# A change to a kernel

A Trainium2 kernel in Tile. Each change is traced through the code before it is run; then its result is given, and at the end why.

## The inputs

From the reference program:

~~~python
kernel_name = 'mk_flamingo_gated_d2_seqx_r4_2cfd16'
~~~

The reference program's inputs, by name, type and shape:

~~~text
x: float32 [4, 512, 512]
ctx_1024: float32 [4, 512, 256]
g_xattn: float32 [2]
g_ffn: float32 [2]
L0_xattn_Wq: float32 [128, 256]
L0_xattn_bq: float32 [128]
L0_xattn_Wk: float32 [128, 256]
L0_xattn_bk: float32 [128]
L0_ffn_Wg: float32 [8, 512, 512]
L0_ffn_Wu: float32 [8, 512, 512]
L0_ffn_Wd: float32 [8, 512, 512]
L0_ffn_Ga: float32 [2, 512, 64]
L0_ffn_Gb: float32 [2, 64, 512]
L0_ffn_Ua: float32 [2, 512, 64]
L0_ffn_Ub: float32 [2, 64, 512]
L0_ffn_Da: float32 [2, 512, 64]
L0_ffn_Db: float32 [2, 64, 512]
L0_ffn_Wr: float32 [512, 8]
L0_ffn_temperature: float32 [1]
L1_xattn_Wq: float32 [512, 512]
L1_xattn_bq: float32 [512]
L1_xattn_Wk: float32 [256, 512]
L1_xattn_bk: float32 [512]
L1_xattn_Wv: float32 [256, 512]
L1_xattn_bv: float32 [512]
L1_xattn_Wkv_dca: float32 [256, 1024]
L1_xattn_bkv_dca: float32 [1024]
L1_xattn_qn_w: float32 [32]
L1_xattn_qn_b: float32 [32]
L1_xattn_kn_w: float32 [32]
L1_xattn_kn_b: float32 [32]
L1_xattn_kn_dca_w: float32 [32]
L1_xattn_kn_dca_b: float32 [32]
L1_xattn_Wo: float32 [512, 512]
L1_xattn_bo: float32 [512]
L1_ffn_rms_weight: float32 [512]
L1_ffn_router_w: float32 [512, 8]
L1_ffn_w_gate: float32 [8, 512, 256]
L1_ffn_w_up: float32 [8, 512, 256]
L1_ffn_w_down: float32 [8, 256, 512]
L1_ffn_sw_gate: float32 [512, 256]
L1_ffn_sw_up: float32 [512, 256]
L1_ffn_sw_down: float32 [256, 512]
~~~

## The kernel

This version passes the check below. Parts that the changes do not touch are left out, as marked.

~~~python
import math
from contextlib import ExitStack
import concourse.bass as bass
import concourse.tile as tile
from concourse import mybir
from concourse.masks import make_identity
from concourse._compat import with_exitstack
FP = mybir.dt.float32
BF = mybir.dt.bfloat16
I32 = mybir.dt.int32
AF = mybir.ActivationFunctionType
ALU = mybir.AluOpType
AX = mybir.AxisListType
PSUM = bass.MemoryType.PSUM
P = 128
B, S, D = 4, 512, 512
NT = B * S // P
NC = D // P
TB = S // P
E0, F0, R0, NL0 = 8, 512, 64, 2
# ... lines 21 to 24 left out
CD = 256
H, HD, DCA = 16, 32, 16
S2 = S - DCA
E1, F1 = 8, 256
SLOTS0 = 5
SLOTS = (2 * B * S + E1 * (P - 1)) // P
ROWS = B * S + P
WIDE = D + E1
# ... lines 33 to 35 left out
R_BQ, R_BK, R_BO, R_DCA, R_G = 0, D, 2 * D, 3 * D, 5 * D
# ... lines 37 to 70 left out
):
    nc = tc.nc
    const = ctx.enter_context(tc.tile_pool(name="const", bufs=1))
    small = ctx.enter_context(tc.tile_pool(name="small", bufs=4))
    xlnp = tc.alloc_tile_pool(name="xlnp", bufs=2)
    xp = tc.alloc_tile_pool(name="x0", bufs=1)
    x_sb = xp.tile([P, NT, D], FP, tag="x", name="x0_sb")
    phase = []
    def open_psum(name, banks):
        phase[:] = [tc.alloc_tile_pool(name=name, bufs=1, space=PSUM), banks]
    def close_psum():
        phase[0].release()
    def bank(name):
        return phase[0].tile([P, 512], FP, tag="bank", bufs=phase[1], name=name)
    def two_banks(name):
        return phase[0].tile([P, 2, 512], FP, tag="two", bufs=2, name=name)
# ... lines 87 to 96 left out
    def load_ctx(pool, b):
        t = pool.tile([P, CD // P, S], FP, tag="ctx", name=f"ctx_{b}")
        load_rows(t, ctx_t[b])
        return t
# ... lines 101 to 110 left out
    before = const.tile([P, P], BF, tag="before", name="before")
# ... lines 112 to 114 left out
    table0 = tc.dram_tile([ROWS, WIDE], FP, name="table0")
    table1 = tc.dram_tile([ROWS, WIDE], FP, name="table1")
    sum0 = tc.dram_tile([ROWS, D], FP, name="sum0")
# ... lines 118 to 140 left out
        before, before, pattern=[[1, P]], compare_op=ALU.is_gt, fill=0.0, base=0, channel_multiplier=-1
# ... lines 142 to 145 left out
    for k, (first, step) in enumerate(((0, 1), (B * S, 1), (-B * S, -1))):
# ... lines 147 to 153 left out
    def rsqrt(src, shape, scale, eps):
        a = small.tile(shape, FP, tag="rs_a", name="rs_a")
        r = small.tile(shape, FP, tag="rs_r", name="rs_r")
        t = small.tile(shape, FP, tag="rs_t", name="rs_t")
        nc.vector.tensor_scalar(a, src, scale, eps, ALU.mult, ALU.add)
        nc.scalar.activation(t, a, AF.Sqrt)
        nc.vector.reciprocal(r, t)
        nc.vector.tensor_tensor(t, r, r, ALU.mult)
        nc.vector.tensor_tensor(t, t, a, ALU.mult)
        nc.vector.tensor_scalar(t, t, -0.5, 1.5, ALU.mult, ALU.add)
        nc.vector.tensor_tensor(r, r, t, ALU.mult)
        return r
    def normed_transposed(b, rms, table=None):
        st = small.tile([P, TB, 6], FP, tag="ln_st", name="ln_st")
        mv = small.tile([P, TB, 2], FP, tag="ln_mv", name="ln_mv")
# ... lines 169 to 180 left out
        for t in range(TB):
            i = b * TB + t
            xln = xlnp.tile([P, D], FP, tag="xln", name=f"xln_{i}")
# ... lines 184 to 188 left out
            tp = bank(f"xlnT_{i}").rearrange("p (c q) -> p c q", c=NC)
            for c in range(NC):
                nc.tensor.transpose(tp[:, c, :], xln[:, c * P : (c + 1) * P], ident)
            dst = xT[:, :, i * P : (i + 1) * P]
# ... lines 193 to 199 left out
    def top_two(pool, v):
        picked = []
        for k in range(2):
            m = pool.tile([P, NT], FP, tag=f"top_m{k}", name=f"top_m{k}")
            nc.vector.tensor_reduce(m, v, AX.X, ALU.max)
            sc = pool.tile([P, NT, E0], FP, tag="top_sc", name="top_sc")
            nc.vector.tensor_tensor(sc, v, over_experts(m), ALU.is_equal)
            nc.vector.tensor_tensor(sc, sc, rank, ALU.mult)
            ms = pool.tile([P, NT], FP, tag="top_ms", name="top_ms")
            nc.vector.tensor_reduce(ms, sc, AX.X, ALU.max)
            oh = pool.tile([P, NT, E0], FP, tag=f"top_oh{k}", name=f"top_oh{k}")
            nc.vector.tensor_tensor(oh, sc, over_experts(ms), ALU.is_equal)
# ... lines 212 to 215 left out
    def router_logits(wr_sb, name):
        lg = bank(name)
        for i in range(NT):
            for c in range(NC):
                nc.tensor.matmul(
                    lg[:, i * E0 : (i + 1) * E0],
# ... lines 222 to 226 left out
        return lg[:, 0 : NT * E0].rearrange("p (i e) -> p i e", e=E0)
    def places(pool, sel):
        run = pool.tile([P, NT + 1, E0], BF, tag="run", name="run")
# ... lines 230 to 232 left out
        n = (NT + 1) * E0
        pp = bank("places")[:, :n]
        for w, v, first in ((before, sel, True), (all_ones, run, False)):
            nc.tensor.matmul(
                pp, lhsT=w, rhs=v.rearrange("p i e -> p (i e)"), start=first, stop=not first
            )
        return pp.rearrange("p (i e) -> p i e", e=E0)
    def slot_parts(pool, slot, shape):
        parts = []
        for name, op, arg in (("row", ALU.bitwise_and, P - 1), ("col", ALU.arith_shift_right, 7)):
# ... lines 243 to 247 left out
            parts.append(tf)
        return parts
    def one_hots(pool, row, col, i0, first, n):
# ... lines 251 to 253 left out
        def along(v, width):
            return v.unsqueeze(2).to_broadcast([P, ni, width])
        def spread(k, width):
            return lanes[:, k : k + width].unsqueeze(1).to_broadcast([P, ni, width])
        nc.vector.tensor_tensor(hot_r, spread(0, P), along(row, P), ALU.is_equal)
        nc.vector.tensor_tensor(hot_c[:, :, 2, :], spread(first, n), along(col, n), ALU.is_equal)
# ... lines 260 to 264 left out
    def slot_rows(pool, idx, pi):
# ... lines 266 to 268 left out
        nc.vector.scalar_tensor_tensor(f, pi[:, :n], float(P), f, ALU.mult, ALU.add)
# ... lines 270 to 274 left out
    def slot_tiles(sp, tiles, table, total, width, rms):
        nf = width // P
# ... lines 277 to 285 left out
        def turn(j):
            t = tiles[j]
            tp = bank(f"gotT_{t.name}").rearrange("p (c q) -> p c q", c=NC)
            for c in range(NC):
                nc.tensor.transpose(tp[:, c, :], t.got[:, c * P : (c + 1) * P], ident)
            t.h_t = sp.tile([P, NC, P], FP, tag="h_t", bufs=2, name=f"h_t_{t.name}")
            if rms:
                w = cols_sb[:, C_RMS : C_RMS + NC].unsqueeze(2).to_broadcast([P, NC, P])
                nc.vector.tensor_tensor(t.h_t, tp, w, ALU.mult)
            else:
                nc.vector.tensor_copy(t.h_t, tp)
            t.w = t.scale(t.got[:, D:])
        def up(j):
            t = tiles[j]
            t.gate_up, t.down = t.weights()
            gu = two_banks(f"gu_{t.name}").rearrange("p k f -> p (k f)")[:, : 2 * width]
            parts = t.gate_up(0)
            n = 2 * width // len(parts)
# ... lines 304 to 312 left out
            act = sp.tile([P, width], FP, tag="slot_act", bufs=2, name=f"act_{t.name}")
            t.mid = sp.tile([P, width], FP, tag="slot_mid", bufs=2, name=f"mid_{t.name}")
            nc.scalar.activation(act, gu[:, :width], AF.Silu)
            nc.vector.tensor_tensor(t.mid, act, gu[:, width:], ALU.mult)
        def turn_mid(j):
            t = tiles[j]
            tp = bank(f"midT_{t.name}")[:, :width].rearrange("p (c q) -> p c q", c=nf)
            for f in range(nf):
                nc.tensor.transpose(tp[:, f, :], t.mid[:, f * P : (f + 1) * P], ident)
            t.mid_t = sp.tile([P, nf, P], FP, tag="mid_t", bufs=2, name=f"mid_t_{t.name}")
            nc.scalar.copy(t.mid_t, tp)
        def down(j):
            t = tiles[j]
            py = bank(f"y_{t.name}")
# ... lines 327 to 331 left out
            nc.scalar.activation(y, py, AF.Copy, scale=t.w)
# ... lines 333 to 342 left out
        turn(0)
        for j in range(n + 1):
            if j > 0:
                turn_mid(j - 1)
            if j + 1 < n:
                turn(j + 1)
            if j < n:
                up(j)
            if j > 0:
                down(j - 1)
            if j + 3 < n:
# ... lines 354 to 363 stand in the diff
    first_expert0 = load_expert0(0)
    with tc.tile_pool(name="att0", bufs=2) as wk:
        zeros = wk.tile([P, WIDE], FP, tag="zeros", bufs=1, name="zeros")
        nc.gpsimd.memset(zeros, 0.0)
        for t in (table0, table1, sum0, out):
            nc.scalar.dma_start(out=t[B * S :, :], in_=zeros[:, : t.shape[1]])
        for b in range(B):
            ctx_sb = ctxs.pop(b)
            if b + 1 < B:
                ctxs[b + 1] = load_ctx(ctxp, b + 1)
            qk = []
            for name, w, col in (("q", wq0_sb, C_BQ0), ("k", wk0_sb, C_BK0)):
                pp = bank(f"{name}0p_{b}")
                for c in range(CD // P):
                    nc.tensor.matmul(
                        pp,
                        lhsT=w[:, c, :],
                        rhs=ctx_sb[:, c, :],
                        start=(c == 0),
                        stop=(c == CD // P - 1),
                    )
                t = wk.tile([P, S], FP, tag=name, name=f"{name}0_{b}")
                nc.vector.tensor_scalar(t, pp, cols_sb[:, col : col + 1], None, ALU.add)
                qk.append(t)
            q_t, k_t = qk
            a_t = wk.tile([P, TB, S], FP, tag="a_t", name=f"a_t_{b}")
            for m in range(TB):
                pe = bank(f"e0_{b}_{m}")
                nc.tensor.matmul(
                    pe, lhsT=q_t[:, m * P : (m + 1) * P], rhs=k_t, start=True, stop=True
                )
                nm = small.tile([P, 1], FP, tag="a_nm", name="a_nm")
                nc.vector.tensor_reduce(nm, pe, AX.X, ALU.max, negate=True)
                att = wk.tile([P, S], FP, tag="att", bufs=3, name=f"att_{b}_{m}")
                sm = small.tile([P, 1], FP, tag="a_sm", name="a_sm")
                nc.scalar.activation(att, pe, AF.Exp, bias=nm, accum_out=sm)
                rs = small.tile([P, 1], FP, tag="a_rs", name="a_rs")
                nc.vector.reciprocal(rs, sm)
                nc.vector.tensor_scalar(att, att, rs, None, ALU.mult)
                tp = bank(f"attT_{b}_{m}").rearrange("p (c q) -> p c q", c=TB)
                for c in range(TB):
                    nc.tensor.transpose(tp[:, c, :], att[:, c * P : (c + 1) * P], ident)
                evacuate(a_t[:, :, m * P : (m + 1) * P], tp)
            normed_transposed(b, False)
            for t in range(TB):
                i = b * TB + t
                po = bank(f"xm_{i}")
# ... lines 411 to 418 left out
                nc.vector.scalar_tensor_tensor(
                    x_sb[:, i, :], po, tg[:, 0:1], x_sb[:, i, :], ALU.mult, ALU.add
                )
                nc.sync.dma_start(out=sum0[i * P : (i + 1) * P, :], in_=x_sb[:, i, :])
    att0.close()
    for b in range(B):
        normed_transposed(b, False, table0)
    xp.release()
    att1 = ExitStack()
    wp1 = att1.enter_context(tc.tile_pool(name="wp1", bufs=1))
    wq1_sb = wp1.tile([P, NC, D], FP, tag="wq1", name="wq1_sb")
    wk1_sb = wp1.tile([P, CD // P, D], FP, tag="wk1", name="wk1_sb")
    wv1_sb = wp1.tile([P, CD // P, D], FP, tag="wv1", name="wv1_sb")
    rows_sb = wp1.tile([P, 3 * D], FP, tag="rows", name="rows_sb")
    kd_bd = wp1.tile([P, B, NC, 4 * DCA], FP, tag="kd_bd", name="kd_bd")
    vd_bd = wp1.tile([P, B, D], FP, tag="vd_bd", name="vd_bd")
    qcols = wp1.tile([P, 4], FP, tag="qcols", name="qcols")
    ones = wp1.tile([P, HD], FP, tag="ones", name="ones")
    with tc.tile_pool(name="exp0", bufs=1) as wk:
        w0 = wk.tile([P, NT, E0], FP, tag="w0", name="w0")
        row0 = wk.tile([P, NT, E0], FP, tag="row0", name="row0")
        col0 = wk.tile([P, NT, E0], FP, tag="col0", name="col0")
        idx0 = wk.tile([P, E0, NT], I32, tag="idx0", name="idx0")
        most = wk.tile([P, 1], I32, tag="most", name="most")
        with tc.tile_pool(name="route0", bufs=1) as rp:
            def wide(name):
                return rp.tile([P, NT, E0], FP, tag=name, name=name)
            def thin(name):
                return rp.tile([P, NT], FP, tag=name, name=name)
            def shares(w, name):
                s, rs = thin(f"{name}_s"), thin(f"{name}_r")
                nc.vector.tensor_reduce(s, w, AX.X, ALU.add)
                nc.vector.tensor_scalar(rs, s, 1e-8, None, ALU.max)
                nc.vector.reciprocal(rs, rs)
                nc.vector.tensor_tensor(w, w, over_experts(rs), ALU.mult)
# ... lines 454 to 469 left out
            nc.vector.tensor_reduce(none, w0, AX.X, ALU.add)
# ... lines 471 to 473 left out
            oh1, _, oh2, _ = top_two(rp, dist)
# ... lines 475 to 481 left out
            sel = rp.tile([P, NT + 1, E0], BF, tag="sel", name="sel")
# ... lines 483 to 485 left out
            nc.scalar.dma_start(
                out=table0[: B * S, D:].rearrange("(i p) e -> p i e", p=P), in_=w0
            )
            place = places(rp, sel)
            at = wide("at")
            nc.vector.scalar_tensor_tensor(
                at, place[:, :NT, :], 1.0, sel[:, :NT, :], ALU.add, ALU.mult
            )
            nc.vector.tensor_scalar(at, at, -1.0, None, ALU.add)
            top = rp.tile([P, 1], FP, tag="top", name="top")
            nc.vector.tensor_reduce(top, place[:, NT, :], AX.X, ALU.max)
            nc.vector.tensor_copy(most, top)
            r, c = slot_parts(rp, at, [NT, E0])
            nc.vector.tensor_copy(row0, r)
            nc.vector.tensor_copy(col0, c)
        def index0(pool, e, first, n):
            hot_r, hot_c = one_hots(pool, row0[:, :, e], col0[:, :, e], 0, first, n)
            pi = bank(f"slots_{e}_{first}")[:, : 3 * n]
            for i in range(NT):
                nc.tensor.matmul(
                    pi,
                    lhsT=hot_r[:, i, :],
                    rhs=hot_c[:, i].rearrange("p z s -> p (z s)"),
                    start=(i == 0),
                    stop=(i == NT - 1),
                )
            slot_rows(pool, idx0[:, e, first : first + n], pi)
        def weights0(pool, e, tiles):
            if e < NL0:
                for w, a_t, bb, name in zip(
                    tiles, (ga_t, ua_t, da_t), (gb, ub, db), ("g", "u", "d")
                ):
                    la = pool.tile([R0, 512], FP, tag="la", bufs=2, name=f"la_{name}_{e}")
                    lb = pool.tile([R0, 512], FP, tag="lb", bufs=2, name=f"lb_{name}_{e}")
                    nc.sync.dma_start(out=la, in_=a_t[e])
                    nc.sync.dma_start(out=lb, in_=bb[e])
                    for c in range(4):
                        pl = bank(f"lora_{name}_{e}_{c}")
                        nc.tensor.matmul(
                            pl, lhsT=la[:, c * P : (c + 1) * P], rhs=lb, start=True, stop=True
                        )
                        nc.vector.tensor_tensor(w[:, c, :], w[:, c, :], pl, ALU.add)
            return tiles
        def slots0(pool, e, first, n, name, before_first):
            ready = []
            def weights(a):
                if a == 0:
                    ready.append(before_first())
                wg, wu, wd = ready[0]
                return lambda c: (wg[:, c, :], wu[:, c, :]), lambda f: wd[:, f, :]
            return [
                Slots(
                    f"{name}_{e}_{a}",
                    idx0[:, e, first + a : first + a + 1],
                    lambda a=a: weights(a),
                    lambda w: w[:, e : e + 1],
                )
                for a in range(n)
            ]
        ahead = {}
        def enter(e):
            mine = ahead.pop(e)
            if e + 1 < E0:
                ahead[e + 1] = weights0(wk, e + 1, load_expert0(e + 1))
# ... lines 550 to 555 stand in the diff
        slot_tiles(
            wk,
            [t for e in range(E0) for t in slots0(wk, e, 0, SLOTS0, "s0", lambda e=e: enter(e))],
            table0,
            sum0,
# ... lines 561 to 566 stand in the diff
        nc.sync.dma_start(out=rows_sb, in_=rows[0 : 3 * D].partition_broadcast(P))
        bq_sb = rows_sb[:, R_BQ : R_BQ + D]
        bk_sb = rows_sb[:, R_BK : R_BK + D]
        bo_sb = rows_sb[:, R_BO : R_BO + D]
        nc.gpsimd.memset(ones, 1.0)
        nc.vector.tensor_scalar(bo_sb, bo_sb, tg[:, 1:2], None, ALU.mult)
        nc.vector.tensor_scalar(
            qcols[:, 2:4], cols_sb[:, C_QW : C_QB + 1], HD**-0.5, None, ALU.mult
        )
        nc.vector.tensor_scalar(
            qcols[:, 0:2], qcols[:, 2:4], cols_sb[:, C_KW : C_KW + 1], None, ALU.mult
        )
        def heads(t):
            return t.rearrange("p (h d) -> p h d", d=HD)
        def centred(t, n, width):
            h = width // HD
            s = small.tile([P, NC * H], FP, tag="hn_s", bufs=2, name="hn_s")
            t = t.rearrange("p (h d) -> p h d", d=HD)
            nc.vector.tensor_reduce(s[:n, :h], t, AX.X, ALU.add)
            nc.vector.tensor_scalar(s[:n, :h], s[:n, :h], -1.0 / HD, None, ALU.mult)
            nc.vector.tensor_tensor(
                t, t, s[:n, :h].unsqueeze(2).to_broadcast([n, h, HD]), ALU.add
            )
        def squares(pool, raw, n, var):
            sq = pool.tile([P, D], FP, tag="sq", name="sq")
            nc.scalar.activation(sq[:n], raw, AF.Square)
            nc.vector.tensor_reduce(var, heads(sq[:n]), AX.X, ALU.add)
        def head_scaled(raw, n, r):
            nc.gpsimd.tensor_tensor(
                heads(raw), heads(raw), r.unsqueeze(2).to_broadcast([n, H, HD]), ALU.mult
            )
        def transposed(raw, n, name):
            tp = bank(name).rearrange("p (g q) -> p g q", g=NC)
            for g in range(NC):
                nc.tensor.transpose(tp[:, g, :n], raw[:, g * P : (g + 1) * P], ident[:n, :n])
            return tp
        centred(wq1_sb.rearrange("p c d -> p (c d)"), P, NC * D)
        centred(wk1_sb.rearrange("p c d -> p (c d)"), P, CD // P * D)
        centred(bq_sb, P, D)
        centred(bk_sb, P, D)
        with tc.tile_pool(name="dca", bufs=1) as dp:
            nd = B * DCA
            wd_sb = dp.tile([P, CD // P, 2 * D], FP, tag="wdca", name="wdca_sb")
            yd_sb = dp.tile([P, CD // P, nd], FP, tag="yd", name="yd_sb")
# ... lines 611 to 617 left out
            for z in range(2):
                for c in range(CD // P):
                    nc.tensor.matmul(
# ... lines 621 to 624 left out
                        stop=(c == CD // P - 1),
# ... lines 626 to 629 left out
            var = dp.tile([nd, H], FP, tag="var", name="var")
            squares(dp, kd, nd, var)
            r = rsqrt(var, [nd, H], 1.0 / HD, 1e-6)
            head_scaled(kd, nd, r)
            nc.gpsimd.memset(kd_bd, 0.0)
            tp = transposed(kd, nd, "kdT")[:, :, :nd].rearrange("p g (b k) -> p b g k", k=DCA)
            for j in range(4):
                rs = slice(j * HD, (j + 1) * HD)
                for b in range(B):
                    nc.vector.tensor_scalar(
                        kd_bd[rs, b, :, j * DCA : (j + 1) * DCA],
                        tp[rs, b],
                        cols_sb[rs, C_DW : C_DW + 1],
                        cols_sb[rs, C_DB : C_DB + 1],
# ... lines 644 to 646 left out
            pick = dp.tile([nd, B, P], FP, tag="pick", name="pick")
            nc.gpsimd.memset(pick, 1.0)
            nc.gpsimd.affine_select(
                pick.rearrange("p b q -> p (b q)"),
                pick.rearrange("p b q -> p (b q)"),
                pattern=[[-DCA, B], [0, P // DCA], [-1, DCA]],
# ... lines 653 to 659 left out
            for sign, first in ((1, 0), (-1, DCA - 1)):
                nc.gpsimd.affine_select(
                    own_head,
                    own_head,
                    pattern=[[0, NC // 2], [-64 * sign, 2], [-DCA * sign, 4], [0, HD]],
                    compare_op=ALU.is_ge,
                    fill=0.0,
                    base=first,
                    channel_multiplier=sign,
                )
            for b in range(B):
# ... lines 671 to 688 stand in the diff
    for b in range(B):
        nc.sync.dma_start(
            out=x_sb[:, b * TB : (b + 1) * TB, :],
            in_=sum0[b * S : (b + 1) * S, :].rearrange("(t p) d -> p t d", p=P),
        )
    close_psum()
    open_psum("psum1", 3)
    with tc.tile_pool(name="att1", bufs=1) as wk:
        wo1_sb = wk.tile([P, NC, D], FP, tag="wo1", name="wo1_sb")
        load_rows(wo1_sb, wo1)
        class Batch:
            pass
        batches = []
# ... lines 702 to 776 stand in the diff
            r = rsqrt(var, [P, TB, H], 1.0 / HD, 1e-6)
            eds, qs = [], []
            def turned(t):
# ... lines 780 to 786 stand in the diff
                qs.append(q)
            def last_keys(t):
                w = 4 * DCA
                pd = bank(f"d_{b}_{t}")[:, : NC * w].rearrange("p (g w) -> p g w", w=w)
                for g in range(NC):
                    nc.tensor.matmul(
                        pd[:, g, :], lhsT=qs[t][:, g, :], rhs=kd_bd[:, b, g, :], start=True, stop=True
                    )
                sd = pd.rearrange("p g (j k) -> p g j k", k=DCA)
                md = small.tile([P, NC, 4], FP, tag="d_m", name="d_m")
                rd = small.tile([P, NC, 4], FP, tag="d_r", name="d_r")
                ed = wk.tile([P, NC, 4, DCA], FP, tag="ed", bufs=4, name=f"ed_{b}_{t}")
                def over_keys(s):
                    return s.unsqueeze(3).to_broadcast([P, NC, 4, DCA])
                nc.vector.tensor_reduce(md, sd, AX.X, ALU.max)
                nc.vector.tensor_tensor(ed, sd, over_keys(md), ALU.subtract)
                nc.scalar.activation(ed, ed, AF.Exp)
                nc.vector.tensor_reduce(rd, ed, AX.X, ALU.add)
                nc.vector.reciprocal(rd, rd)
                nc.gpsimd.tensor_tensor(ed, ed, over_keys(rd), ALU.mult)
# ... lines 807 to 815 stand in the diff
                tp = bank(f"edT_{b}_{t}")[:, : 2 * P].rearrange("p (z q) -> p z q", z=2)
                for z in range(2):
# ... lines 818 to 840 stand in the diff
            nc.gpsimd.tensor_copy(wide, it.nm[g].unsqueeze(3).to_broadcast([P, TB, 4, HD]))
            tp = bank(f"nmT_{b}_{g}").rearrange("p (t q) -> p t q", t=TB)
            for t in range(TB):
                nc.tensor.transpose(tp[:, t, :], wide[:, t].rearrange("p j d -> p (j d)"), ident)
            q = it.q_t[:, g, :]
            nc.vector.scalar_tensor_tensor(
                q, tp.rearrange("p t q -> p (t q)"), 1.0 / HD, q, ALU.mult, ALU.add
            )
        def keys_of(c):
# ... lines 850 to 874 stand in the diff
            if c == 0:
                it.po = phase[0].tile([P, S], FP, tag="o", name=f"o_{b}_{g}")
            for j in range(4):
                h = g * 4 + j
                nc.tensor.matmul(
                    it.po[j * HD : (j + 1) * HD, :],
                    lhsT=it.v[:n, c, h * HD : (h + 1) * HD],
                    rhs=pt[:n, j, :],
                    start=(c == 0),
                    stop=(c == TB - 1),
# ... lines 885 to 897 stand in the diff
            nc.vector.reciprocal(rs, rs)
            nc.vector.tensor_tensor(q, q, rs, ALU.mult)
            rows_of = slice(g % 2 * 64, g % 2 * 64 + 64)
            pv = bank(f"dv_{b}_{g}")
            nc.tensor.matmul(
                pv,
                lhsT=vd_bd[rows_of, b, g * P : (g + 1) * P],
                rhs=it.pd_t[rows_of, g // 2, :],
                start=True,
                stop=True,
            )
            nc.vector.scalar_tensor_tensor(
                q, pv, cols_sb[:, C_BV + g : C_BV + g + 1], q, ALU.add, ALU.add
            )
        def output(b, t):
            it = batches[b]
            i = b * TB + t
            py = bank(f"y_{i}")
            for g in range(NC):
                nc.tensor.matmul(
                    py,
                    lhsT=it.q_t[:, g, t * P : (t + 1) * P],
                    rhs=wo1_sb[:, g, :],
# ... lines 921 to 983 stand in the diff
    for b in range(B):
        normed_transposed(b, True, table1)
    xlnp.release()
    with tc.tile_pool(name="exp1", bufs=1, side="right") as wk:
        wgu = wk.tile([P, E1, NC * 2 * F1], FP, tag="wgu", name="wgu")
        wd = wk.tile([P, E1, F1 // P * D], FP, tag="wd", name="wd")
        idx = wk.tile([P, SLOTS], I32, tag="idx", name="idx")
        owner = wk.tile([P, SLOTS], I32, tag="owner", name="owner")
        owners = wk.tile([P, SLOTS, E1], FP, tag="owners", name="owners")
        shp = tc.alloc_tile_pool(name="shared1", bufs=1, side="right")
        shared = []
        for name, src in (("swg", sg1), ("swu", su1), ("swd", sd1)):
            t = shp.tile([P, *((2, 512) if name == "swd" else (4, 256))], FP, tag=name, name=name)
            load_rows(t, src)
            shared.append(t)
# ... lines 999 to 1001 left out
        with tc.tile_pool(name="route1", bufs=1) as rp:
# ... lines 1003 to 1013 left out
            nc.vector.tensor_tensor(p2, m2, m1, ALU.subtract)
# ... lines 1015 to 1022 left out
            nc.scalar.dma_start(
                out=table1[: B * S, D:].rearrange("(i p) e -> p i e", p=P), in_=w1
            )
            cnt = rp.tile([P, E1], FP, tag="cnt", name="cnt")
            tiles = rp.tile([P, E1], I32, tag="tiles", name="tiles")
            ends = rp.tile([P, E1], FP, tag="ends", name="ends")
            base = rp.tile([P, E1], FP, tag="base", name="base")
            nc.vector.tensor_scalar(cnt, place[:, NT, :], float(P - 1), None, ALU.add)
# ... lines 1031 to 1038 left out
            nc.vector.tensor_tensor(base, ends, cnt, ALU.subtract)
            nc.vector.tensor_scalar(base, base, float(P), None, ALU.mult)
            at = rp.tile([P, NT, E1], FP, tag="at", name="at")
            nc.vector.tensor_tensor(
                at, place[:, :NT, :], base.unsqueeze(1).to_broadcast([P, NT, E1]), ALU.add
            )
            slot = rp.tile([P, 2, NT], FP, tag="slot", name="slot")
            for k, oh in enumerate((oh1, oh2)):
                nc.vector.tensor_tensor(oh, oh, at, ALU.mult)
                nc.vector.tensor_reduce(slot[:, k, :], oh, AX.X, ALU.add)
            row1, col1 = slot_parts(rp, slot, [2, NT])
            pi = bank("slots")[:, : 3 * SLOTS]
# ... lines 1051 to 1073 left out
            nc.vector.tensor_reduce(own, ge, AX.X, ALU.add)
            nc.vector.tensor_scalar(own, own, float(E1 - 1), None, ALU.min)
            nc.vector.tensor_copy(owner, own)
            nc.vector.tensor_scalar(owners[:, :, 0:1], ge[:, :, 0:1], -1.0, 1.0, ALU.mult, ALU.add)
            nc.vector.tensor_tensor(owners[:, :, 1:], ge[:, :, :-1], ge[:, :, 1:], ALU.subtract)
        def shared_up(b):
            mid = shp.tile([P, F1 // P, S], FP, tag="mid", bufs=2, name=f"mid_{b}")
            for f in range(F1 // P):
                gu = two_banks(f"gu_{b}_{f}")
                for k in range(2):
                    for c in range(NC):
                        nc.tensor.matmul(
                            gu[:, k, :],
                            lhsT=shared[k][:, c, f * P : (f + 1) * P],
                            rhs=xT[:, c, b * S : (b + 1) * S],
# ... lines 1089 to 1091 left out
                act = shp.tile([P, S], FP, tag="act", bufs=2, name=f"act_{b}_{f}")
# ... lines 1093 to 1095 left out
        def shared_down(b, mid):
            for t in range(TB):
                i = b * TB + t
                po = bank(f"po_{i}")
# ... lines 1100 to 1107 left out
                nc.vector.scalar_tensor_tensor(
                    x_sb[:, i, :], po, tg[:, 3:4], x_sb[:, i, :], ALU.mult, ALU.add
                )
                nc.sync.dma_start(out=out[i * P : (i + 1) * P, :], in_=x_sb[:, i, :])
        mids = []
        for b in range(B):
            mids.append(shared_up(b))
            if b > 0:
                shared_down(b - 1, mids[b - 1])
        shared_down(B - 1, mids[-1])
        shp.release()
        def slots1(pool, j):
            gate_up, down = (w.rearrange("p e f -> p (e f)") for w in (wgu, wd))
            def weights():
                e = nc.tensor.value_load(owner[0:1, j : j + 1], min_val=0, max_val=E1 - 1)
# ... lines 1123 to 1127 left out
            def scale(w):
                t = pool.tile([P, E1 + 1], FP, tag="wt", bufs=4, name=f"wt_{j}")
                nc.vector.tensor_tensor(t[:, :E1], w, owners[:, j, :], ALU.mult)
                nc.vector.tensor_reduce(t[:, E1:], t[:, :E1], AX.X, ALU.add)
                return t[:, E1:]
            return Slots(f"s1_{j}", idx[:, j : j + 1], weights, scale)
        with tc.tile_pool(name="slots1", bufs=1) as sp:
            slot_tiles(sp, [slots1(sp, j) for j in range(SLOTS)], table1, out, F1, True)
    close_psum()
def kernel(**inputs):
# ... lines 1138 to 1193 left out
    for name, a in arrays.items():
        a = np.ascontiguousarray(a)
        in_map[f"in_{name}"] = a
        args.append(
            nc.dram_tensor(f"in_{name}", a.shape, mybir.dt.from_np(a.dtype), kind="ExternalInput").ap()
        )
    args.append(nc.dram_tensor("out", (ROWS, D), FP, kind="ExternalOutput").ap())
# ... lines 1201 to 1204 left out
~~~

## The check

Each version is built for the chip and then run in the instruction-level simulator with its race detector on. The run must end, and the outputs must be finite and agree with the reference within bounds. A version can fail by a data race, a semaphore race, a deadlock, NaN or inf, wrong values, a read of memory that it has not written, or a refusal by the build. The simulator fills memory that was never written with NaN and refuses most reads of bytes that still belong to an earlier tile. Tile gives a tile its slot at its first write; tiles of one tag take their slots in the order in which the code first writes them, while other ready work may be reordered; a deadlock over slots is found when the kernel is built. The race detector takes semaphore waits and drains, with what follows from them, as order. Queue order serves between TensorE's matmuls and transposes, except in the row-tile case below; on another engine it does not order a compute instruction's write after an earlier compute instruction's read, whatever the distance. It also counts as data races, when nothing orders them, two engines on one PSUM bank and 32-partition quadrant, reads included; two matmuls from different row tiles of one tiling mode into one bank and quadrant; and two Pool instructions in which different Q7 cores both read or both write the same 16 partitions, the cores being counted from each operand's start partition. A wait on an engine's compute instruction covers its earlier compute instructions. Most reads of SBUF or PSUM bytes last written under another tensor's name are refused, padding included.

## Change 1, to the kernel above

~~~diff
--- before.py
+++ after.py
@@ -354,10 +354,10 @@
                 fetch(j + 3)
     ffn0 = ExitStack()
     wp0 = ffn0.enter_context(tc.tile_pool(name="wp0", bufs=2, side="right"))
-    def load_expert0(e):
+    def load_expert0(e, pool=wp0):
         tiles = []
         for name, src in (("wg", wg0), ("wu", wu0), ("wd", wd0)):
-            t = wp0.tile([P, 4, 512], FP, tag=name, name=f"{name}0_{e}")
+            t = pool.tile([P, 4, 512], FP, tag=name, name=f"{name}0_{e}")
             load_rows(t, src[e])
             tiles.append(t)
         return tiles
@@ -550,6 +550,20 @@
                 if e + 2 < E0:
                     index0(wk, e + 2, 0, SLOTS0)
             return mine
+        with tc.If(nc.values_load(most[0:1, 0:1], min_val=0, max_val=B * S) > SLOTS0 * P):
+            wpx = tc.alloc_tile_pool(name="wpx", bufs=1, side="right")
+            for e in range(E0):
+                w = weights0(wk, e, load_expert0(e, wpx))
+                index0(wk, e, SLOTS0, NT - SLOTS0)
+                slot_tiles(
+                    wk,
+                    slots0(wk, e, SLOTS0, NT - SLOTS0, "x0", lambda w=w: w),
+                    table0,
+                    sum0,
+                    F0,
+                    False,
+                )
+            wpx.release()
         index0(wk, 0, 0, SLOTS0)
         ahead[0] = weights0(wk, 0, first_expert0)
         index0(wk, 1, 0, SLOTS0)
@@ -561,6 +575,7 @@
             F0,
             False,
         )
+        ctx1 = load_ctx(wp1, 0)
         load_rows(wq1_sb, wq1)
         load_rows(wk1_sb, wk1)
         load_rows(wv1_sb, wv1)
@@ -671,18 +686,6 @@
                 pp = bank(f"vd_{b}")
                 nc.tensor.matmul(pp, lhsT=pick[:, b, :], rhs=vd, start=True, stop=True)
                 nc.vector.tensor_tensor(vd_bd[:, b, :], pp, own_head, ALU.mult)
-        with tc.If(nc.values_load(most[0:1, 0:1], min_val=0, max_val=B * S) > SLOTS0 * P):
-            for e in range(E0):
-                w = weights0(wk, e, load_expert0(e))
-                index0(wk, e, SLOTS0, NT - SLOTS0)
-                slot_tiles(
-                    wk,
-                    slots0(wk, e, SLOTS0, NT - SLOTS0, "x0", lambda w=w: w),
-                    table0,
-                    sum0,
-                    F0,
-                    False,
-                )
     ffn0.close()
     xp = ctx.enter_context(tc.tile_pool(name="x1", bufs=1, side="right"))
     x_sb = xp.tile([P, NT, D], FP, tag="x", name="x1_sb")
@@ -702,75 +705,43 @@
         for b in range(B):
             t = Batch()
             t.q_t = xT[:, :, b * S : (b + 1) * S]
-            t.nm = {}
+            t.nm, t.acc = {}, {}
             batches.append(t)
-        batches[0].ctx = load_ctx(wk, 0)
+        batches[0].ctx = ctx1
         def projections(b):
             it = batches[b]
-            ctx_sb = it.ctx
-            it.k1_t = wk.tile([P, NC, S], FP, tag="k1_t", bufs=2, name=f"k1_t_{b}")
-            it.v = wk.tile([P, TB, D], FP, tag="v", bufs=2, name=f"v_{b}")
-            var = small.tile([P, TB * H + TB], FP, tag="hn_v", bufs=2, name=f"var_{b}")
-            hv = var[:, : TB * H].rearrange("p (t h) -> p t h", h=H)
-            tv = var[:, TB * H :]
-            st = small.tile([P, TB, 6], FP, tag="ln_st", name="ln_st")
-            mv = small.tile([P, TB, 2], FP, tag="ln_mv", name="ln_mv")
-            for t in range(TB):
-                nc.vector.bn_stats(st[:, t, :], x_sb[:, b * TB + t, :])
-                nc.vector.bn_aggr(mv[:, t, :], st[:, t, :])
-            nc.vector.tensor_scalar(tv, mv[:, :, 1], float(HD), HD * (1e-5 - 1e-6), ALU.mult, ALU.add)
             def product(name, w, n, lhs):
                 pp = bank(name)
                 for c in range(n):
                     nc.tensor.matmul(
                         pp, lhsT=lhs(c), rhs=w[:, c, :], start=(c == 0), stop=(c == n - 1)
                     )
-                return pp
-            raws = []
+                    if c % 2 and c < n - 1:
+                        yield
+                done.append(pp)
+            done = []
+            st = small.tile([P, TB, 6], FP, tag="ln_st", name="ln_st")
+            mv = small.tile([P, TB, 2], FP, tag="ln_mv", name="ln_mv")
             for t in range(TB):
-                ts = slice(t * P, (t + 1) * P)
-                pk = product(f"k_{b}_{t}", wk1_sb, CD // P, lambda c: ctx_sb[:, c, ts])
-                raw = wk.tile([P, D], FP, tag="raw", bufs=4, name=f"kraw_{b}_{t}")
-                nc.vector.tensor_tensor(raw, pk, bk_sb, ALU.add)
-                squares(wk, raw, P, hv[:, t, :])
-                raws.append(raw)
-                if t % 2:
-                    yield
-            r = rsqrt(var, [P, TB * H + TB], 1.0 / HD, 1e-6)
-            rh = r[:, : TB * H].rearrange("p (t h) -> p t h", h=H)
-            rt = r[:, TB * H :]
-            for half in ((0, 1), (2, 3)):
-                for t in half:
-                    head_scaled(raws[t], P, rh[:, t, :])
-                    ts = slice(t * P, (t + 1) * P)
-                    pv = product(f"v_{b}_{t}", wv1_sb, CD // P, lambda c: ctx_sb[:, c, ts])
-                    nc.scalar.copy(it.v[:, t, :], pv)
-                yield
-                if half[0] and b + 1 < B:
-                    batches[b + 1].ctx = load_ctx(wk, b + 1)
-                for t in half:
-                    tp = transposed(raws[t], P, f"kT_{b}_{t}")
-                    nc.scalar.activation(
-                        it.k1_t[:, :, t * P : (t + 1) * P], tp, AF.Copy, bias=1.0
-                    )
-                yield
+                nc.vector.bn_stats(st[:, t, :], x_sb[:, b * TB + t, :])
+                nc.vector.bn_aggr(mv[:, t, :], st[:, t, :])
+            r = rsqrt(mv[:, :, 1], [P, TB], 1.0, 1e-5)
             for t in range(TB):
                 i = b * TB + t
                 xln = xlnp.tile([P, D], FP, tag="xln", name=f"xln_{i}")
                 nc.vector.tensor_scalar(
-                    xln, x_sb[:, i, :], mv[:, t, 0:1], rt[:, t : t + 1], ALU.subtract, ALU.mult
+                    xln, x_sb[:, i, :], mv[:, t, 0:1], r[:, t : t + 1], ALU.subtract, ALU.mult
                 )
                 tp = transposed(xln, P, f"xlnT_{i}")
                 nc.scalar.copy(it.q_t[:, :, t * P : (t + 1) * P], tp)
-                if t % 2:
-                    yield
+                yield
             var = small.tile([P, TB, H], FP, tag="hn_v", bufs=2, name=f"qvar_{b}")
             raws = []
             for t in range(TB):
                 ts = slice(t * P, (t + 1) * P)
-                pq = product(f"q_{b}_{t}", wq1_sb, NC, lambda c: it.q_t[:, c, ts])
+                yield from product(f"q_{b}_{t}", wq1_sb, NC, lambda c: it.q_t[:, c, ts])
                 raw = wk.tile([P, D], FP, tag="raw", bufs=4, name=f"qraw_{b}_{t}")
-                nc.vector.tensor_tensor(raw, pq, bq_sb, ALU.add)
+                nc.vector.tensor_tensor(raw, done.pop(), bq_sb, ALU.add)
                 squares(wk, raw, P, var[:, t, :])
                 raws.append(raw)
                 yield
@@ -780,7 +751,7 @@
                 head_scaled(raws[t], P, r[:, t, :])
                 tp = transposed(raws[t], P, f"qT_{b}_{t}")
                 q = wk.tile([P, NC, P], FP, tag="q", bufs=2, name=f"qd_{b}_{t}")
-                for dst, k in ((it.q_t[:, :, t * P : (t + 1) * P], 0), (q, 2)):
+                for dst, k in ((q, 2), (it.q_t[:, :, t * P : (t + 1) * P], 0)):
                     nc.scalar.activation(
                         dst, tp, AF.Identity, scale=qcols[:, k : k + 1], bias=qcols[:, k + 1 : k + 2]
                     )
@@ -807,9 +778,34 @@
                 eds.append(ed)
             for t in range(0, TB, 2):
                 for what in (turned, last_keys):
-                    what(t)
-                    what(t + 1)
-                    yield
+                    for k in range(2):
+                        what(t + k)
+                        yield
+            it.k1_t = wk.tile([P, NC, S], FP, tag="k1_t", bufs=2, name=f"k1_t_{b}")
+            it.v = wk.tile([P, TB, D], FP, tag="v", bufs=2, name=f"v_{b}")
+            var = small.tile([P, TB, H], FP, tag="hn_v", bufs=2, name=f"kvar_{b}")
+            raws = []
+            for t in range(TB):
+                ts = slice(t * P, (t + 1) * P)
+                yield from product(f"k_{b}_{t}", wk1_sb, CD // P, lambda c: it.ctx[:, c, ts])
+                raw = wk.tile([P, D], FP, tag="raw", bufs=4, name=f"kraw_{b}_{t}")
+                nc.vector.tensor_tensor(raw, done.pop(), bk_sb, ALU.add)
+                squares(wk, raw, P, var[:, t, :])
+                raws.append(raw)
+                yield
+            r = rsqrt(var, [P, TB, H], 1.0 / HD, 1e-6)
+            for t in range(TB):
+                head_scaled(raws[t], P, r[:, t, :])
+                ts = slice(t * P, (t + 1) * P)
+                yield from product(f"v_{b}_{t}", wv1_sb, CD // P, lambda c: it.ctx[:, c, ts])
+                nc.scalar.copy(it.v[:, t, :], done.pop())
+                yield
+            if b + 1 < B:
+                batches[b + 1].ctx = load_ctx(wp1, b + 1)
+            for t in range(TB):
+                tp = transposed(raws[t], P, f"kT_{b}_{t}")
+                nc.scalar.activation(it.k1_t[:, :, t * P : (t + 1) * P], tp, AF.Copy, bias=1.0)
+                yield
             it.pd_t = wk.tile([P, 2, S], FP, tag="pd_t", name=f"pd_t_{b}")
             for t in range(TB):
                 ef = eds[t].rearrange("p g j k -> p (g j k)")
@@ -818,23 +814,26 @@
                     nc.tensor.transpose(tp[:, z, :], ef[:, z * P : (z + 1) * P], ident)
                 nc.scalar.copy(it.pd_t[:, :, t * P : (t + 1) * P], tp)
             yield
-        def maxima(b, g, t, heads_of):
+        def four_scores(name, n, width, lhs, rhs):
+            sc = phase[0].tile([P, 4, S], FP, tag="sc", name=name)
+            for j in range(4):
+                rs = slice(j * HD, (j + 1) * HD)
+                nc.tensor.matmul(
+                    sc[:n, j, :width], lhsT=lhs(rs), rhs=rhs(rs), start=True, stop=True
+                )
+            return sc
+        def maxima(b, g, t):
             it = batches[b]
-            if t == 0 and heads_of[0] == 0:
+            if t == 0:
                 it.nm[g] = small.tile([P, TB, 4], FP, tag="s_nm", name=f"nm_{b}_{g}")
-            for j in heads_of:
-                rs = slice(j * HD, (j + 1) * HD)
-                pm = bank(f"m_{b}_{g}_{t}_{j}")
-                nc.tensor.matmul(
-                    pm[:, :S2],
-                    lhsT=it.q_t[rs, g, t * P : (t + 1) * P],
-                    rhs=it.k1_t[rs, g, :S2],
-                    start=True,
-                    stop=True,
-                )
-                nc.vector.tensor_reduce(
-                    it.nm[g][:, t, j : j + 1], pm[:, :S2], AX.X, ALU.max, negate=True
-                )
+            sc = four_scores(
+                f"m_{b}_{g}_{t}",
+                P,
+                S2,
+                lambda rs: it.q_t[rs, g, t * P : (t + 1) * P],
+                lambda rs: it.k1_t[rs, g, :S2],
+            )
+            nc.vector.tensor_reduce(it.nm[g][:, t, :], sc[:, :, :S2], AX.X, ALU.max, negate=True)
         def shifted(b, g):
             it = batches[b]
             wide = wk.tile([P, TB, 4, HD], FP, tag="wide", name=f"wide_{b}_{g}")
@@ -850,25 +849,23 @@
             return P if c < TB - 1 else P - DCA
         def exponents(b, g, c):
             it, n = batches[b], keys_of(c)
-            sc = phase[0].tile([P, 4, S], FP, tag="sc", name=f"sc_{b}_{g}_{c}")
-            for j in range(4):
-                rs = slice(j * HD, (j + 1) * HD)
-                nc.tensor.matmul(
-                    sc[:n, j, :],
-                    lhsT=it.k1_t[rs, g, c * P : c * P + n],
-                    rhs=it.q_t[rs, g, :],
-                    start=True,
-                    stop=True,
-                )
+            sc = four_scores(
+                f"sc_{b}_{g}_{c}",
+                n,
+                S,
+                lambda rs: it.k1_t[rs, g, c * P : c * P + n],
+                lambda rs: it.q_t[rs, g, :],
+            )
             it.pt = wk.tile([P, 4, S], FP, tag="pt", bufs=2, name=f"pt_{b}_{g}_{c}")
             nc.scalar.activation(it.pt[:n], sc[:n], AF.Exp)
             if c == 0:
                 it.pt0 = it.pt
             elif c == 1:
-                it.acc = wk.tile([P, 4, S], FP, tag="acc", name=f"acc_{b}_{g}")
-                nc.gpsimd.tensor_tensor(it.acc, it.pt0, it.pt, ALU.add)
+                acc = it.acc[g] = wk.tile([P, 4, S], FP, tag="acc", name=f"acc_{b}_{g}")
+                nc.gpsimd.tensor_tensor(acc, it.pt0, it.pt, ALU.add)
             else:
-                nc.gpsimd.tensor_tensor(it.acc[:n], it.acc[:n], it.pt[:n], ALU.add)
+                acc = it.acc[g]
+                nc.gpsimd.tensor_tensor(acc[:n], acc[:n], it.pt[:n], ALU.add)
             return it.pt
         def weighted(b, g, c, pt):
             it, n = batches[b], keys_of(c)
@@ -885,13 +882,13 @@
                 )
             if c == TB - 1:
                 nc.scalar.copy(it.q_t[:, g, :], it.po)
-        def normalized(b, g, acc):
+        def normalized(b, g):
             it = batches[b]
             q = it.q_t[:, g, :]
             ps = bank(f"s_{b}_{g}")
             for j in range(4):
                 nc.tensor.matmul(
-                    ps[j * HD : (j + 1) * HD, :], lhsT=ones, rhs=acc[:, j, :], start=True, stop=True
+                    ps[j * HD : (j + 1) * HD, :], lhsT=ones, rhs=it.acc[g][:, j, :], start=True, stop=True
                 )
             rs = wk.tile([P, S], FP, tag="rs", name=f"rs_{b}_{g}")
             nc.scalar.copy(rs, ps)
@@ -921,63 +918,61 @@
                     start=(g == 0),
                     stop=(g == NC - 1),
                 )
+                if g == 1:
+                    yield
             nc.vector.scalar_tensor_tensor(
                 x_sb[:, i, :], py, tg[:, 1:2], x_sb[:, i, :], ALU.mult, ALU.add
             )
             nc.gpsimd.tensor_tensor(x_sb[:, i, :], x_sb[:, i, :], bo_sb, ALU.add)
+            yield
         with tc.manual_schedule(engines={mybir.EngineType.PE}):
             per = NC * TB
             ahead = 5
             slots = [(b, g, c) for b in range(B) for g in range(NC) for c in range(TB)]
             steps = {b: projections(b) for b in range(B)}
-            due_at = [17, 16, 15, 15, 14, 13, 13, 12, 11, 10, 9, 8, 7, 6, 6, 5, -2]
-            pending = []
-            def step(b):
-                next(steps[b], None)
-            def look_ahead(n, heads_of):
+            outs = {(b, t): output(b, t) for b in range(B) for t in range(TB)}
+            plan = [2, 2, 2, 2, 2, 2, 2, 2, 2, 2, 2, 2, 2, 2, 2, 2]
+            lead = ahead + len(plan)
+            jobs = {}
+            def at(n, call):
+                jobs.setdefault(max(n, -1), []).append(call)
+            def look_ahead(n):
                 if n < len(slots):
                     b, g, t = slots[n]
-                    maxima(b, g, t, heads_of)
-                    if t == TB - 1 and heads_of[-1] == 3:
-                        pending.append((n - ahead + 1, lambda: shifted(b, g)))
-            for _ in steps[0]:
-                pass
+                    maxima(b, g, t)
+                    if t == TB - 1:
+                        at(n - ahead + 1, lambda: shifted(b, g))
+            for b in range(B):
+                first = per * b
+                for g in range(NC):
+                    at(first + g * TB + TB, lambda b=b, g=g: normalized(b, g))
+                at(first + 1, lambda b=b: next(steps[b]))
+                for t, n in enumerate((2, 3, 9, 10)):
+                    for k in range(2):
+                        at(first + per + n, lambda b=b, t=t: next(outs[b, t]))
+                for k, many in enumerate(plan):
+                    for _ in range(many):
+                        at(first - lead + k, lambda b=b: next(steps[b]))
+            for call in jobs.pop(-1):
+                call()
             for n in range(ahead):
-                look_ahead(n, (0, 1))
-                look_ahead(n, (2, 3))
-                if pending:
-                    pending.pop()[1]()
+                look_ahead(n)
+                for call in jobs.pop(-1, []):
+                    call()
             before_that = None
             for n in range(len(slots) + per):
-                if n < len(slots):
-                    now = slots[n]
+                now = slots[n] if n < len(slots) else None
+                if now is not None:
                     pt = exponents(*now)
-                else:
-                    now = None
-                look_ahead(n + ahead, (0, 1))
                 if before_that is not None:
                     weighted(*before_that)
-                look_ahead(n + ahead, (2, 3))
-                due = [p for p in pending if p[0] <= n]
-                pending = [p for p in pending if p[0] > n]
-                for _, call in due:
-                    call()
-                for b in range(1, B):
-                    for k in due_at:
-                        if n == max(per * b - k, 0):
-                            step(b)
-                if now is not None:
-                    b, g, c = now
-                    before_that = (b, g, c, pt)
-                    if c == TB - 1:
-                        acc = batches[b].acc
-                        pending.append((n + 1, lambda b=b, g=g, acc=acc: normalized(b, g, acc)))
-                        if g == NC - 1:
-                            for t in range(TB):
-                                pending.append((n + 3 + t, lambda b=b, t=t: output(b, t)))
-                else:
-                    before_that = None
-            assert not pending
+                todo = jobs.get(n, [])
+                if todo:
+                    todo.pop(0)()
+                look_ahead(n + ahead)
+                while todo:
+                    todo.pop(0)()
+                before_that = None if now is None else (*now, pt)
     att1.close()
     close_psum()
     open_psum("psum2", 4)
~~~

### Trace

1. Hunks in order.
 - `load_expert0` gains a `pool` argument.
 - The overflow `tc.If` moves ahead of the main expert-0 pass. Its weights come from a new right-side pool `wpx` (bufs=1, tags wg/wu/wd).
 - `ctx1 = load_ctx(wp1, 0)` moves the context tile from `wk` to `wp1`.
 - The old `If` after the `dca` section is removed.
 - `projections` is reordered: LN and q first, then k, v and kT, with more yields and a separate rsqrt for LN.
 - `turned` writes `q` before `q_t`.
 - `four_scores` is new, so `maxima` uses tag "sc" instead of "bank".
 - `acc` becomes per g.
 - `output` becomes a generator.
 - The schedule becomes a `jobs` dictionary.

2. Moved `If`. It reads `most` (`nc.vector.tensor_copy(most, top)`), `row0`, `col0` and `table0`, all written above it. It writes `idx0[:, e, 5:16]`, while the main pass writes and reads columns 0..4. Does the order of expert contributions to `sum0` matter? Each slot row adds to `sum0`, so only rounding differs. The gather and scatter lines are left out, but both passes use the same `slot_tiles`.

3. Slots of `wpx`. At e=0, three tiles are written, then read by `slot_tiles`. At e=1, the loads need those tiles free, and all their readers stand earlier in the code. At e=7 the pattern is the same, then `wpx.release()`. The right-side stack holds wp0 below and wpx above, released in the right order before `ffn0.close()`. `first_expert0` stays in wp0 and is not recycled by the branch.

4. Space. `wpx` takes 3 x 8192 = 24576 bytes per partition. `wp1` grows by 2*512*4 = 4096. At the `If`, the known pools include wp0 49152, wp1 about 38 KiB, xT 32 KiB if allocated whole, and xlnp 4 KiB. The exp0 pool is partly hidden (got, y and one-hot tiles), as is const. Before the change, `dca` (wdca 8 KiB, pick 2 KiB, sq 2 KiB, and others) stood where wpx now stands, and the two are never open together. The total cannot be formed from printed lines, so this stays a residual risk.

5. Yields of `projections`. xln gives 4. Each q product (n=4) yields at c=1 only, plus one after it: 8. turned/last_keys gives 8. Each k product (n=2) yields nothing inside, since c=1 is not < 1, so k gives 4. v gives 4, kT gives 4, and pd_t gives 1. The sum is 33. Calls: plan sums to 32, plus `at(first + 1, ...)`, makes 33. There is no StopIteration and nothing is left unissued. `output` has 2 yields and 2 calls.

6. Timing of batch b, with lead = 21. Steps run at n = first-21 .. first-6, two per n. Batch 0 clamps to -1 (32 calls). Batch 1 (first=16) has n=-5..-1 clamped, which is 10 calls after batch 0's, then n=0..10. Is k1_t complete before the first maxima of the batch? kT is nexts 29..32, at first-7 and first-6, and `look_ahead(n + ahead)` reaches slot `first` at n=first-5. It is. For batch 1 that is n=10 against 11.

7. Shift. For t=3, `at(n - ahead + 1, ...)` gives first+4g-1, one step after that g's last maxima (first+4g-2) and before `exponents` at first+4g. The prefill case n=3 gives -1 and is popped in the same loop. Later ones land at the loop's n+1, so no job is added to a list already drained.

8. Tag "sc", bufs=1, with PE in written order. At n=0, exponents writes four banks and Exp reads them; maxima(5) writes next and waits for Exp; the reduce reads it; then exponents(1). Could Exp wait on a later PE instruction? Exp writes pt (bufs=2), and pt(n) needs weighted(n-2), issued in loop n-1, so no. It also needs the Pool add, whose inputs are older. Each head j is its own row tile and its own bank j (512 fp32 each), so no two row tiles share a bank and quadrant. The next tile waits for the reader. Banks: 3 + 4 + 1 = 8.

9. `maxima` reads `sc[:, :, :S2]`, P rows by 4 by 496, exactly what `sc[:n, j, :width]` wrote. Output `[P,4]` matches `nm[g][:, t, :]`. Exponents with n=112 are read as `sc[:n]`. VectorE has only one PSUM input here.

10. Tag "bank", 3 slots, with half-finished products held across yields. Does another bank tile get in between? Next 5 is q0's first half and next 6 its second. Pairs are odd then even and appended together, as are the two output halves. Only `look_ahead`, which uses "sc", can come between them, when the first half is popped first. No PE wait cycle arises.

11. acc, bufs=1. acc(g) is first written at first+4g+1. The preceding `normalized` runs at first+4g, after `weighted(...)` of the last chunk and its copy into q_t in that same loop. At the batch edge, normalized(b,3) is at first+16 and acc of b+1 at first+17. "o": the new po is written one loop after the copy.

12. ed, bufs=4. Batch b's pd_t step reads them at first+1. Batch b+1's last_keys(0) is next 15, k=7, at first-5+7 = first+2. That margin is one step, and it holds; for b=0 it is n=1 against n=2. pd_t, bufs=1: normalized(b-1,3) reads at first, and the new write is at first+1. normalized(b,0), at first+4, finds it ready.

13. raw (4): four qraw are released by `turned` before kraw begins, and kraw by kT before the next batch. v and k1_t (2) reuse batch b-2. hn_v (2) alternates q and k. Tile "q" (2) goes turned, turned, last_keys, last_keys. ctx (1 in wp1): `load_ctx(wp1, b + 1)` stands after the last v product and before the next batch's k loop. `done.pop()` follows each completed product.

14. LN values: the old form was rsqrt((32v + 32(1e-5-1e-6))/32 + 1e-6) = rsqrt(v + 1e-5), and the new call passes scale 1.0 and eps 1e-5. They are the same. The swap in `turned` writes disjoint destinations from one PSUM tile.

15. Outputs: t=0 at first+18, after normalized(b,3) at first+16. The last is 48+26 = 74 < 80, so all jobs run. Names: `at` is rebound by route1 only after the schedule ends, and `acc` is local in both branches of `exponents`.

16. Weighing. No ordering, count or value fault was found. The riskiest new access is the ed reuse one step after its reader, closed by `at(first + 1, lambda b=b: next(steps[b]))`. The remaining doubt is room for `wpx` and its opening inside the `If`. The forecast is that the version passes.

Verdict before the run: it passes the check (chance of passing: 80 in 100).

### Result

The version passed the check. It also gave the right result on a Trainium2 chip.

## Why change 1 passed

A near version deadlocked:

~~~text
DeadlockException: Deadlock detected!
Tile ctx_1_7567 (needed by I-7568, InstDMACopy from kernel.py::96) is waiting for a slot of tag 'ctx' of pool 'wp1' (bufs=1); all of that tag's slots are held by ctx_0_7181.
Tile wg0_0_1203 (needed by I-1202, BassTileConditionalBlock from kernel.py::553) is waiting for a slot of tag 'wg' of pool 'wp0' (bufs=2); only 1 of that tag's slots is held (by wg0_0_130), but this control-flow block can't start until as many are free as its body uses.
If the tiles on a line above must be live at the same time, raise bufs= for their tag or give some of them another tag.
  line 1192, in kernel: with tile.TileContext(nc) as tc:
~~~

From that version to this one:

~~~diff
--- before.py
+++ after.py
@@ -355,8 +355,8 @@
     ffn0 = ExitStack()
     wp0 = ffn0.enter_context(tc.tile_pool(name="wp0", bufs=2, side="right"))
-    def load_expert0(e):
+    def load_expert0(e, pool=wp0):
         tiles = []
         for name, src in (("wg", wg0), ("wu", wu0), ("wd", wd0)):
-            t = wp0.tile([P, 4, 512], FP, tag=name, name=f"{name}0_{e}")
+            t = pool.tile([P, 4, 512], FP, tag=name, name=f"{name}0_{e}")
             load_rows(t, src[e])
             tiles.append(t)
@@ -552,6 +552,7 @@
             return mine
         with tc.If(nc.values_load(most[0:1, 0:1], min_val=0, max_val=B * S) > SLOTS0 * P):
+            wpx = tc.alloc_tile_pool(name="wpx", bufs=1, side="right")
             for e in range(E0):
-                w = weights0(wk, e, load_expert0(e))
+                w = weights0(wk, e, load_expert0(e, wpx))
                 index0(wk, e, SLOTS0, NT - SLOTS0)
                 slot_tiles(
@@ -563,4 +564,5 @@
                     False,
                 )
+            wpx.release()
         index0(wk, 0, 0, SLOTS0)
         ahead[0] = weights0(wk, 0, first_expert0)
@@ -956,4 +958,6 @@
             for n in range(ahead):
                 look_ahead(n)
+                for call in jobs.pop(-1, []):
+                    call()
             before_that = None
             for n in range(len(slots) + per):
~~~

The easiest place to break was the moved `tc.If`. It now stands before `ahead[0] = weights0(wk, 0, first_expert0)`, so the first expert's weights are loaded but not yet consumed when the block must start.

`wp0` has two slots per tag. One `wg` slot is held by `wg0_0_130`, the `first_expert0` tile. The near version's block called `load_expert0(e)` for eight experts from `wp0`. Its message says the block for `wg0_0_1203` "can't start until as many are free as its body uses", with only one slot held. The body therefore wanted both slots. The holder is released only by readers written after the block, and these need `la`, `lb` and `bank` tiles, whose tags the block's body writes first, so the two wait for each other. That rule comes from the message.

This version draws the block's weights from `wpx = tc.alloc_tile_pool(name="wpx", bufs=1, side="right")` through `load_expert0(e, wpx)`. No `wp0` slot is needed inside the block. The last hunk, `for call in jobs.pop(-1, []):`, is a separate repair that frees no slot: without it the `shifted(0, 0)` job, filed under -1 during the prefill, would never be called. The `ctx_1_7567` line of the message is likely a consequence: the readers of `ctx_0_7181` come after the stuck block, and `load_ctx(wp1, b + 1)` stands unchanged here. In the kernel before the change, the block stood after the main `slot_tiles` call, when `first_expert0` had been used up.

The trace in hindsight. The forecast was right. Step 3 came nearest: "`first_expert0` stays in wp0 and is not recycled by the branch".

Step 4 is false in "`dca` ... stood where wpx now stands". `dca` opens after the main expert pass in both versions, on the default side; `wpx` opens before that pass, on the right.

Steps 5 to 12 and 15 recount correctly: 33 yields, lead 21, 8 banks, last output job at 74 of 80 loops.

The build settles the open doubt over room for `wpx` and its opening inside the block. Steps 2 and 4 leaned on left-out gather lines and a partial space total.

To carry over. When a `tc.If` block is moved ahead of the readers of a tile loaded earlier, check whether its body draws on that tile's tag: the block starts only when as many of that tag's slots are free as its body takes for new tiles.
